# A change to a kernel

A Trainium2 kernel in raw Bass. Each change is traced through the code before it is run; then its result is given, and at the end why.

## The inputs

The reference program's inputs, by name, type and shape:

~~~text
x: float32 [50000, 128]
src: int32 [12500]
dst: int32 [12500]
edge_type_16: int32 [12500]
edge_weight: float32 [12500]
L0_gnn_pool_w: float32 [128, 128]
L0_gnn_pool_b: float32 [128]
L0_gnn_ln_pool_g: float32 [128]
L0_gnn_ln_pool_b: float32 [128]
L0_gnn_final_w: float32 [256, 128]
L0_gnn_final_b: float32 [128]
L0_gnn_ln_final_g: float32 [128]
L0_gnn_ln_final_b: float32 [128]
L0_gnn_coeff_raw: float32 []
L1_gnn_weight: float32 [9, 128, 128]
L1_gnn_comp: float32 [16, 8]
L1_gnn_bias: float32 [128]
~~~

## The kernel

This version passes the check below. Parts that the changes do not touch are left out, as marked.

~~~python
from contextlib import ExitStack
import concourse.bass as bass
from concourse import mybir
P = 128
CH = 4
SRC = CH
NB = 8
REL = 16
PARTS = 3
LN_EPS = 1e-5
SKIP = 1 << 20
SLOTS = 4
UNROLL = 2 * SLOTS
TYPE_TILES = 2 * SLOTS
PAIR = 2
# ... lines 16 to 23 left out
def need(eng, sem, count):
    if isinstance(count, int) and count <= 0:
        return
    eng.wait_ge(sem, count)
class Chain:
    def __init__(self, eng, sem):
        self.eng, self.sem, self.count, self.base = eng, sem, 0, 0
    def mark(self, ins):
        ins.then_inc(self.sem, 1)
        self.count += 1
        return self.count
    def need(self, at):
        self.eng.wait_ge(self.sem, self.base + at)
    def link(self, ins):
        self.need(self.mark(ins))
def run_steps(eng, plan, step, chain=None, marks=()):
    marks = list(marks)
    for first, last, unrolled in plan:
        if not unrolled:
            for s in range(first, last + 1):
                step(0, s)
            continue
        assert first % SLOTS == 0 and unrolled % SLOTS == 0 and (last - first + 1) % unrolled == 0
        loops = (last - first + 1) // unrolled
        with eng.Fori(0, loops) as i:
            if chain:
                before, base, per_pass = chain.count, chain.base, unrolled * marks.pop(0)
                chain.base = i * per_pass + base
            for c in range(first, first + unrolled):
                step(i * (unrolled // SLOTS), c)
        if chain:
            assert chain.count - before == per_pass, ("marks in a pass", chain.count - before)
            chain.base = base + (loops - 1) * per_pass
def gnn_kernel(nc, x, src_cols, dst_cols, dst_next_cols, dst_rows, dst_prev_rows, type_line,
               weight_cols, pool_w, pool_b, ln_pool_g, ln_pool_b, final_w, final_b, ln_final_g, ln_final_b,
               coeff_raw, weight, comp, bias, out):
    N, D = x.shape
    TILES = src_cols.shape[1]
    EP = TILES * P
    ROWS = CH * P
    DENSE = -(-N // ROWS)
    TAIL = (N - (DENSE - 1) * ROWS) // CH
    EDGE = -(-TILES // CH)
    GROUPS = DENSE + EDGE
    LAST_TILES = TILES - (EDGE - 1) * CH
# ... lines 69 to 75 stand in the diff
    PLAN_A = [(0, LOOP_A - 1, 0), (LOOP_A, LOOP_A_END - 1, UNROLL), (LOOP_A_END, LOOP_E - 1, 0),
              (LOOP_E, LOOP_E_END - 1, SLOTS), (LOOP_E_END, LAST_A, 0)]
# ... lines 78 to 81 left out
    x1_table = nc.dram_tensor("x1_table", [N, D], F32).ap()
    mask_line = nc.dram_tensor("mask_line", [1, TILES * P], U8).ap()
    x_dst_table = nc.dram_tensor("x_dst_table", [P, TILES * D], F32).ap()
    with ExitStack() as ctx:
        def sb(name, shape, dt=F32):
            return ctx.enter_context(nc.sbuf_tensor(name, shape, dt))
        def sem(name):
            return ctx.enter_context(nc.semaphore(name))
# ... lines 90 to 99 stand in the diff
        comp_rest = sb("comp_rest", [PARTS * REL, 2, NB])
        comp_rep = sb("comp_rep", [PARTS * REL, NB, P], BF16)
        part_mask = sb("part_mask", [P, 2, PARTS])
        rel_id = sb("rel_id", [PARTS * REL, 1])
        one = sb("one", [P, 1])
        ones_sq = sb("ones_sq", [P, P])
        soft = sb("soft", [P, 7])
        src_i = sb("src_i", [P, TILES], I32)
# ... lines 108 to 111 left out
        e_scale = sb("e_scale", [P, TILES])
        e_weight = sb("e_weight", [P, TILES])
        inv_deg = sb("inv_deg", [P, TILES])
        same_prev = sb("same_prev", [P, EP], U8)
# ... lines 116 to 119 left out
        carry_col = sb("carry_col", [TILES, 1])
        same_rows = sb("same_rows", [TILES, P], U8)
# ... lines 122 to 140 stand in the diff
        agg_line = agg_all[:, :, :].rearrange("p t d -> p (t d)")
        types = y_root[0:PARTS * REL, 24 * D:24 * D + TYPE_TILES * P].bitcast(I32)
        def bias_rows(k, n):
            return y_root[0:PARTS, (12 + 2 * k) * D:(12 + 2 * k + n) * D].rearrange("p (v d) -> p v d", v=n)
# ... lines 145 to 149 left out
        y_rows = agg_now[:, 1, :, :].rearrange("p (b t) d -> p b t d", b=2)
        ps = ctx.enter_context(nc.psum_tensor("ps", [P, 8, 512], F32))
# ... lines 152 to 166 stand in the diff
        def sems(name, n):
            return [sem(f"{name}{j}") for j in range(n)]
        rows_in, dst_in, src_in = sems("rows_in", SLOTS), sems("dst_in", SLOTS), sems("src_in", SLOTS)
        dst_stored = sems("dst_stored", SLOTS)
        x1_stored, x1_scattered, out_stored = sems("x1_stored", 2), sems("x1_scattered", 2), sems("out_stored", 2)
        x1_in, out_scattered = sems("x1_in", SLOTS), sems("out_scattered", SLOTS)
        full = (DENSE - 1) * ROWS
# ... lines 174 to 192 stand in the diff
            assert (c - first) % every == 0
            return SLOTS // every * i + (c - first) // every
        block = ctx.enter_context(nc.Block())
        @block.sync
        def _(sp):
            def load(i, c):
                g, slot = SLOTS * i + c, c % SLOTS
# ... lines 200 to 209 left out
            sp.dma_start(w_raw[:, W_TOP, :], final_w[0:D, :]).then_inc(S["first_in"], 16)
            load(0, 0)
            for tile, ap in ((d_cur, dst_rows), (d_prev, dst_prev_rows)):
                sp.dma_start(tile[:, :], ap).then_inc(S["rows_of_dst_in"], 16)
            sp.dma_start(w_raw[:, W_POOL, :], pool_w).then_inc(S["pool_in"], 16)
# ... lines 215 to 222 stand in the diff
                    sp.dma_start(mask_line.rearrange("o (t e) -> (o t) e", e=P), same_rows[:, :]).then_inc(S["mask_stored"], 16)
                    load(0, 2)
                    sp.wait_ge(S["mask_stored"], 16)
                    sp.dma_start(same_prev[:, :], mask_line.broadcast_to([P, EP])).then_inc(S["masks_in"], 16)
# ... lines 227 to 231 left out
                if is_tile(c, 0):
                    slot = c % SLOTS
                    sp.wait_ge(dst_in[slot], 16 * since(i, c + SLOTS, slot, SLOTS))
                    sp.dma_start(x_dst_table[:, bass.ds(s * D, D)], x_dst[:, slot, :]).then_inc(dst_stored[slot], 16)
# ... lines 236 to 262 stand in the diff
            for tile, ap in ((src_i, src_cols), (dst_i, dst_cols)):
                pool.dma_start(tile[:, :], ap).then_inc(S["index_in"], 16)
            pool.memset(zero[:, :], 0.0).then_inc(S["const_ready"], 1)
            pool.memset(one[:, :], 1.0).then_inc(S["const_ready"], 1)
# ... lines 267 to 276 left out
            last_node = pool.to_reg(N - 1)
            def indirect(*args):
# ... lines 279 to 314 stand in the diff
                    gather_src(t)
# ... lines 316 to 321 stand in the diff
                    if d == 0:
# ... lines 323 to 329 stand in the diff
            for s in range(LAST_A + 1):
                step(s)
            n_even = len([g for g in range(EDGE) if (g + DENSE + 4) % 2 == 0])
            for b, n in ((0, n_even), (1, EDGE - n_even)):
                short = (GROUPS + 3) % 2 == b
                pool.wait_ge(x1_scattered[b], 16 * (n * CH - (CH - LAST_TILES) * short))
            for j in range(2):
                pool.wait_ge(out_stored[j], 16 * (DENSE // 2))
# ... lines 338 to 344 stand in the diff
            def step_c(s):
# ... lines 346 to 359 left out
        def _(pe):
            pe.wait_ge(S["ident_ready"], 1)
            pe.wait_ge(S["const_ready"], N_CONST)
# ... lines 363 to 415 stand in the diff
                    last.then_inc(S["pe_c"], 1)
                if is_group(c, 6):
# ... lines 418 to 426 stand in the diff
                pe.wait_ge(S["deg_dve"], 1)
                pe.matmul(GT[0:1, 0:TILES], seg[:, 1, P - 1:P], ident[0:TILES, 0:TILES], start=True, stop=True)
# ... lines 429 to 449 left out
            def step_c(i, c):
# ... lines 451 to 466 left out
                def coefficients(n):
                    if c < PAIRS:
                        need(pe, S["dve_prod"], PAIR * (s - 1) + n + 1)
                        for m in range(NB):
                            last = pe.matmul(CB[n][:, cols(m, m + 1)], comp_rep[:, m, :],
                                             onehot[:, bass.ds((s * PAIR + n) * P, P)], start=True, stop=True,
                                             skip_group_check=True)
                        last.then_inc(S["pe_cb"], 1)
                coefficients(0)
                if 0 <= c - 3 < PAIRS:
                    pe.wait_ge(S["dve_sum"], s - 2)
                    need(pe, S["dve_y"], s - 3)
                    for n in range(PAIR):
                        last = pe.transpose(ST[:, cols(n, n + 1)], sums[:, 1 - b, n, :], ident[:, :])
# ... lines 481 to 484 left out
        def _(act):
            vectors = (final_b, bias, pool_b, ln_final_g, ln_final_b, ln_pool_g, ln_pool_b)
            def vector_in(v, landed):
# ... lines 488 to 497 stand in the diff
            act.wait_ge(S["soft_act"], 1)
            nc.scalar.activation(soft[:, 3:4], soft[:, 2:3], ACT.Ln, bias=1.0).then_inc(S["soft_act"], 1)
# ... lines 500 to 504 left out
                    act.dma_start(comp_raw[k * REL:(k + 1) * REL, :], comp).then_inc(S["edges_in"], 16)
# ... lines 506 to 558 stand in the diff
                        last = nc.scalar.activation(outb[:, b, m, :], Y[1 - b][:, cols(m, m + 1)], ACT.Copy,
                                                    scale=st[:, 7, ROOT + m:ROOT + m + 1])
                    last.then_inc(S["act_o"], 1)
                elif is_group(c, 7):
# ... lines 563 to 568 stand in the diff
                b = c % 2
# ... lines 570 to 574 left out
                if 0 <= c - 4 < PAIRS:
# ... lines 576 to 581 left out
                    for n in range(PAIR):
                        last = nc.scalar.activation(outb[:, b, PAIR * (c // 2 % 2) + n, :], y_rows[:, b, n, :],
                                                    ACT.Copy, scale=st[:, 7, n:n + 1])
                    last.then_inc(S["act_out"], 1)
            run_steps(act, PLAN_C, step_c)
        @block.vector
# ... lines 588 to 594 stand in the diff
                own.link(dve.tensor_reduce(mean, of, AX_X, ALU.add))
# ... lines 596 to 616 left out
            def split_bias(n):
                whole, less, last = (bias_rows(k, n) for k in range(3))
                high, mid = (bias_halves(k, n) for k in range(2))
                own.link(dve.tensor_copy(high, whole))
                own.link(dve.scalar_tensor_tensor(less, high, part_mask[0:PARTS, 0, 1:2], whole, ALU.mult, ALU.add))
# ... lines 622 to 647 stand in the diff
                              ALU.subtract).then_inc(S["setup_dve"], 1)
# ... lines 649 to 655 stand in the diff
                own.mark(dve.tensor_tensor_scan(run, same, same, 1.0, ALU.mult, ALU.min))
                own.link(dve.tensor_copy(deg, same))
                own.link(dve.memset(deg[:, 0:1], 0.0))
                dve.tensor_tensor_scan(pos, deg, deg, 0.0, ALU.mult, ALU.add).then_inc(S["deg_dve"], 1)
# ... lines 660 to 716 left out
            def one_hot(i, c):
                s = SLOTS * i + c
                n = min(TYPE_TILES, TILES - c) if c + TYPE_TILES > LOOP_A_END else TYPE_TILES
                dve.wait_ge(S["types_in"], 8 * i + 16 * (c // TYPE_TILES + 1))
                dve.tensor_scalar(onehot[:, bass.ds(s * P, n * P)], types[:, 0:n * P], rel_id[:, 0:1], None,
                                  ALU.is_equal).then_inc(S["onehot"], 2)
            beside = {0: runs_in_rows, 1: tile_ends, 2: degrees_and_root, 3: columns_and_ids, 4: root_with_bias,
                      5: bases, GROUPS + 3: basis_coefficients}
            def moments(a, b):
                me, m2e, mo, m2o = (bn[:, a:b, k] for k in (1, 2, 4, 5))
                at = own.mark(dve.tensor_tensor(st[:, 0, a:b], me, mo, ALU.subtract))
                own.mark(dve.scalar_tensor_tensor(st[:, 1, a:b], m2e, D * LN_EPS, m2o, ALU.add, ALU.add))
                return at
            def spread(a, b):
                return own.mark(dve.scalar_tensor_tensor(st[:, 2, a:b], st[:, 0, a:b], 0.25, st[:, 0, a:b],
                                                         ALU.mult, ALU.mult))
# ... lines 733 to 839 stand in the diff
                b = c % 2
# ... lines 841 to 885 left out
def kernel(x, src, dst, edge_type_16, edge_weight, L0_gnn_pool_w, L0_gnn_pool_b, L0_gnn_ln_pool_g,
# ... lines 887 to 892 left out
    N, E = x.shape[0], src.shape[0]
# ... lines 894 to 924 left out
~~~

## The check

Each version is built for the chip and then run in the instruction-level simulator with its race detector on. The run must end, and the outputs must be finite and agree with the reference within bounds. A version can fail by a data race, a semaphore race, a deadlock, NaN or inf, wrong values, a read of memory that it has not written, or a refusal by the build. The simulator fills memory that was never written with NaN and refuses most reads of bytes that still belong to an earlier tile. The race detector takes semaphore waits and drains, with what follows from them, as order. Queue order serves between TensorE's matmuls and transposes, except in the row-tile case below; on another engine it does not order a compute instruction's write after an earlier compute instruction's read, whatever the distance. It also counts as data races, when nothing orders them, two engines on one PSUM bank and 32-partition quadrant, reads included; two matmuls from different row tiles of one tiling mode into one bank and quadrant; and two Pool instructions in which different Q7 cores both read or both write the same 16 partitions, the cores being counted from each operand's start partition. A wait on an engine's compute instruction covers its earlier compute instructions. Most reads of SBUF or PSUM bytes last written under another tensor's name are refused, padding included.

## Change 1, to the kernel above

~~~diff
--- before.py
+++ after.py
@@ -69,7 +69,7 @@
     PAIRS = TILES // PAIR
     assert DENSE == TILES and D == P and (N - (DENSE - 1) * ROWS) % CH == 0 and TILES % PAIR == 0
     LAST_A = GROUPS + 6
-    LOOP_A = 2 * SLOTS
+    LOOP_A = 3 * SLOTS
     LOOP_A_END = LOOP_A + (DENSE - 2 - LOOP_A) // UNROLL * UNROLL
     LOOP_E = -(-(DENSE + 7) // SLOTS) * SLOTS
     LOOP_E_END = LOOP_E + (GROUPS - 1 - LOOP_E) // SLOTS * SLOTS
@@ -90,10 +90,11 @@
         ident = sb("ident", [P, P])
         part_id = sb("part_id", [P, 1])
         row_mean = sb("row_mean", [P, 16])
-        w_cen = sb("w_cen", [P, 13, D])
+        w_cen = sb("w_cen", [P, 12, D])
         vec_raw = sb("vec_raw", [P, 7, D])
         vec_cen = sb("vec_cen", [P, 3, D])
-        bias3 = sb("bias3", [PARTS, 2, CH * D], BF16)
+        bias3 = sb("bias3", [PARTS, CH * D], BF16)
+        pool_bias3 = sb("pool_bias3", [PARTS, D], BF16)
         ones3 = sb("ones3", [PARTS, P], BF16)
         comp_raw = sb("comp_raw", [PARTS * REL, NB])
         comp_split = sb("comp_split", [PARTS * REL, PARTS, NB], BF16)
@@ -122,19 +123,18 @@
         rows = sb("rows", [P, SLOTS, CH + 1, D])
         x_dst = sb("x_dst", [P, SLOTS, D])
         xT = sb("xT", [P, 2, CH + 1, D])
-        hp = sb("hp", [P, D])
         pooled = sb("pooled", [P, 2, D])
         work = sb("work", [P, 8 * CH, D])
         agg_now = sb("agg_now", [P, 2, CH, D])
         outb = sb("outb", [P, 2, CH, D])
         junk = sb("junk", [P, 2, CH, D], BF16)
-        bn = sb("bn", [P, 2 * CH + 1, 6])
+        bn = sb("bn", [P, CH + 1, 6])
         st = sb("st", [P, 8, 3 * CH + 1])
-        ysq = sb("ysq", [P, 2, CH])
+        squares = sb("squares", [P, 2, 2 * CH])
         agg_all = sb("agg_all", [P, EDGE * CH, D])
         y_root = sb("y_root", [P, EDGE * CH * D])
         w_raw = y_root[:, 0:12 * D].rearrange("p (w d) -> p w d", w=12)
-        zero = hp
+        zero = pooled[:, 0, :]
         x1 = work[:, 0:2 * CH, :].rearrange("p (b c) d -> p b c d", b=2)
         x1T = work[:, 2 * CH:4 * CH, :].rearrange("p (b c) d -> p b c d", b=2)
         hn = work[:, 4 * CH:8 * CH, :].rearrange("p (b c) d -> p b c d", b=4)
@@ -152,15 +152,14 @@
         def banks(a, n):
             return ps[:, a:a + n, :].rearrange("p b n -> p (b n)")
         XT, H = banks(0, 2), [banks(2, 1), banks(3, 1)]
-        HD, HG = H
-        VT, HE, PT = banks(4, 1), ps[:, 5, 0:D], ps[:, 5, D:2 * D]
+        VT, HE, PT = banks(4, 1), [ps[:, 5, 0:D], ps[:, 5, D:2 * D]], ps[:, 5, 2 * D:3 * D]
         Y = [banks(6, 1), banks(7, 1)]
         CB = [banks(0, 2), banks(2, 2)]
         GT, MT, ST = banks(4, 1), [banks(5, 1), banks(6, 1)], banks(7, 1)
         names = ("first_in", "pool_in", "rest_in", "coeff_in", "e_weight_in", "vectors_in", "bases_in", "rows_of_dst_in", "index_in", "edges_in", "mask_made", "mask_stored",
                  "masks_in", "types_in", "onehot", "comp_ready", "const_ready", "ident_ready", "scat_ready",
-                 "setup_dve", "bases_dve", "soft_dve", "soft_act", "pe_a", "act_a", "pe_b", "pe_bg", "pe_e", "dve_h", "dve_q", "act_q", "dve_m",
-                 "dve_t", "dve_te", "pool_b", "pool_p", "dve_v", "act_x", "pool_x", "pe_c", "pe_cp", "act_c", "dve_scan", "pe_d",
+                 "setup_dve", "bases_dve", "soft_dve", "soft_act", "pe_a", "act_a", "pe_b", "pe_e", "act_h", "dve_q", "act_q", "dve_m",
+                 "dve_t", "dve_te", "pool_b", "pool_p", "pool_e", "e_ready", "dve_v", "dve_x", "pe_c", "pe_cp", "act_c", "dve_scan", "pe_d",
                  "act_y", "act_o", "dve_own", "deg_dve", "deg_pe", "root_centred", "col_sums", "root_ready", "c_own", "pe_g", "act_g",
                  "pe_cb", "dve_prod", "pe_m", "dve_y", "dve_sum", "pe_s", "dve_r", "act_r", "act_out")
         S = {n: sem(n) for n in names}
@@ -174,19 +173,17 @@
         x_groups, x1_groups, out_groups = (
             t[0:full, :].rearrange("(g p c) d -> g p (c d)", p=P, c=CH) for t in (x, x1_table, out))
         x_tail, x1_tail, out_tail = (t[full:N, :].rearrange("(p c) d -> p (c d)", c=CH) for t in (x, x1_table, out))
-        W_TOP, W_POOL, W_BOT, W_ROOT, W_BASE, W_GAM = 0, 1, 2, 3, 4, 12
+        W_TOP, W_POOL, W_BOT, W_ROOT, W_BASE = 0, 1, 2, 3, 4
         GAM_F, BET_F, GAM_P, BET_P = 3, 4, 5, 6
         N_CONST = 7
         TYPE_PARTS = -(-TILES // TYPE_TILES)
-        RES, ROOT = CH + 1, 2 * CH + 1
+        EDG, RES, TOP, ROOT = 0, 1, CH + 1, 2 * CH + 1
         def cols(a, b):
             return slice(a * D, b * D)
         def is_group(c, k):
             return 0 <= c - k < GROUPS
         def is_dense(c, k):
             return 0 <= c - k < DENSE
-        def pool_shares(c, k):
-            return is_dense(c, k)
         def is_tile(c, k):
             return 0 <= c - k < TILES
         def since(i, c, first, every):
@@ -215,8 +212,7 @@
             def step(i, c):
                 s = SLOTS * i + c
                 b = c % 2
-                if is_group(c, -1) and c + 1 < DENSE - 1 and c != 1:
-                    need(sp, S["dve_v"], s - 2)
+                if is_group(c, -1) and c + 1 < SLOTS and c != 1:
                     load(i, c + 1)
                 if c == 0:
                     sp.wait_ge(S["mask_made"], 1)
@@ -236,27 +232,26 @@
                 if c + 1 in (DENSE, DENSE + 2):
                     for j in range(SLOTS):
                         sp.wait_ge(dst_stored[j], 16 * (len(range(j, TILES, SLOTS)) - (c + 1 == DENSE)))
-                if is_group(c, -1) and c + 1 >= DENSE - 1:
-                    need(sp, S["dve_v"], s - 2)
+                if is_group(c, -1) and c + 1 >= SLOTS:
+                    sp.wait_ge(S["dve_v"], s - 2)
                     load(i, c + 1)
                 if c % TYPE_TILES == 0 and is_tile(c, 0):
                     n = min(TYPE_TILES, TILES - c) if c + TYPE_TILES > LOOP_A_END else TYPE_TILES
                     need(sp, S["onehot"], s // SLOTS if isinstance(s, int) else i + c // SLOTS)
                     sp.dma_start(types[:, 0:n * P], type_line[:, bass.ds(s * P, n * P)]
                                  .broadcast_to([PARTS * REL, n * P])).then_inc(S["types_in"], 16)
-                if is_dense(c, 4):
-                    sp.wait_ge(S["act_x"], s - 3)
-                    sp.wait_ge(S["pool_x"], s - 3)
-                    b_ = x1[:, b, :, :].rearrange("p c d -> p (c d)")
-                    tail = c - 4 == DENSE - 1
-                    sp.dma_start(x1_tail if tail else x1_groups[s - 4], b_[0:TAIL] if tail else b_) \
-                        .then_inc(x1_stored[b], 16)
                 if is_dense(c, 7):
                     sp.wait_ge(S["act_o"], s - 6)
                     b_ = outb[:, b, :, :].rearrange("p c d -> p (c d)")
                     tail = c - 7 == DENSE - 1
                     sp.dma_start(out_tail if tail else out_groups[s - 7], b_[0:TAIL] if tail else b_) \
                         .then_inc(out_stored[b], 16)
+                if is_dense(c, 4):
+                    sp.wait_ge(S["dve_x"], s - 3)
+                    b_ = x1[:, b, :, :].rearrange("p c d -> p (c d)")
+                    tail = c - 4 == DENSE - 1
+                    sp.dma_start(x1_tail if tail else x1_groups[s - 4], b_[0:TAIL] if tail else b_) \
+                        .then_inc(x1_stored[b], 16)
             run_steps(sp, PLAN_A, step)
         @block.gpsimd
         def _(pool):
@@ -279,36 +274,26 @@
                 return pool.indirect_dma_start(*args, bounds_check=last_node, oob_is_err=False)
             def by(columns, t):
                 return bass.IndirectOffsetOnAxis(ap=columns[:, t:t + 1].bitcast(U32), axis=0)
+            def gather(rows_of, table, columns, t):
+                return pool.indirect_dma_start(rows_of, None, table, by(columns, t))
             def gather_src(t):
                 slot = t % SLOTS
-                indirect(rows[:, slot, SRC, :], None, x[:, :], by(src_i, t)).then_inc(src_in[slot], 16)
+                gather(rows[:, slot, SRC, :], x[:, :], src_i, t).then_inc(src_in[slot], 16)
             def gather_dst(t):
                 slot = t % SLOTS
                 indirect(x_dst[:, slot, :], None, x[:, :], by(dst_i, t)).then_inc(dst_in[slot], 16)
+            def scale_src(t):
+                slot = t % SLOTS
+                pool.wait_ge(src_in[slot], 16 * (t // SLOTS + 1))
+                r = rows[:, slot, SRC, :]
+                pool.tensor_tensor(r, r, e_scale[:, t:t + 1].broadcast_to([P, D]), ALU.mult).then_inc(S["pool_e"], 1)
             for t in range(2):
                 gather_src(t)
                 gather_dst(t)
+            pool.wait_ge(S["e_ready"], 1)
+            scale_src(0)
             def step(s):
                 b = s % 2
-                if pool_shares(s, 4):
-                    pool.wait_ge(S["dve_m"], s - 3)
-                    need(pool, S["pe_c"], s - 5)
-                    if is_dense(s, 6):
-                        pool.wait_ge(x1_stored[b], 16 * since(0, s, 4 + b, 2))
-                    pool.tensor_scalar(x1[:, b, CH - 1, :], hn[:, (s - 4) % SLOTS, CH - 1, :],
-                                       st[:, 7, ROOT - 1:ROOT], st[:, 3, CH - 1:CH], ALU.mult, ALU.add) \
-                        .then_inc(S["pool_x"], 1)
-                if s == 1:
-                    pool.wait_ge(S["vectors_in"], 16 * 3)
-                if is_tile(s, 1):
-                    pool.wait_ge(S["dve_te"], s)
-                    q = pooled[:, b, :]
-                    pool.tensor_tensor(q, q, vec_raw[:, BET_P, :], ALU.add).then_inc(S["pool_p"], 1)
-                if is_dense(s, 1):
-                    pool.wait_ge(S["dve_t"], s)
-                    h = hn[:, (s - 1) % SLOTS, :, :]
-                    pool.tensor_tensor(h, h, vec_raw[:, BET_F:BET_F + 1, :].broadcast_to([P, CH, D]),
-                                       ALU.add).then_inc(S["pool_b"], 1)
                 if is_tile(s, -2):
                     t = s + 2
                     need(pool, S["pe_a"], s - 1)
@@ -316,6 +301,19 @@
                     if t >= SLOTS:
                         pool.wait_ge(dst_stored[t % SLOTS], 16 * since(0, t, t % SLOTS, SLOTS))
                     gather_dst(t)
+                if is_tile(s, -1):
+                    scale_src(s + 1)
+                if s == 2:
+                    pool.wait_ge(S["vectors_in"], 16 * 4)
+                if is_dense(s, 2):
+                    pool.wait_ge(S["dve_t"], s - 1)
+                    h = hn[:, (s - 2) % SLOTS, :, :]
+                    pool.tensor_tensor(h, h, vec_raw[:, BET_F:BET_F + 1, :].broadcast_to([P, CH, D]),
+                                       ALU.add).then_inc(S["pool_b"], 1)
+                if is_tile(s, 2):
+                    pool.wait_ge(S["dve_te"], s - 1)
+                    q = pooled[:, b, :]
+                    pool.tensor_tensor(q, q, vec_raw[:, BET_P, :], ALU.add).then_inc(S["pool_p"], 1)
                 if is_group(s, 4) and not is_dense(s, 4):
                     d = s - 4 - DENSE
                     n = LAST_TILES if s - 4 == GROUPS - 1 else CH
@@ -323,7 +321,7 @@
                         pool.wait_ge(S["scat_ready"], 1)
                         for j in range(2):
                             pool.wait_ge(x1_stored[j], 16 * (DENSE // 2))
-                    pool.wait_ge(S["act_x"], s - 3)
+                    pool.wait_ge(S["dve_x"], s - 3)
                     for m in range(n):
                         indirect(x1_table[:, :], by(scat_i, d * CH + m), x1[:, b, m, :], None) \
                             .then_inc(x1_scattered[b], 16)
@@ -338,7 +336,7 @@
             def gather_x1(q):
                 slot = q % SLOTS
                 for n in range(PAIR):
-                    indirect(rows[:, slot, n, :], None, x1_table[:, :], by(src_i, q * PAIR + n)) \
+                    gather(rows[:, slot, n, :], x1_table[:, :], src_i, q * PAIR + n) \
                         .then_inc(x1_in[slot], 16)
             for q in range(2):
                 gather_x1(q)
@@ -363,53 +361,33 @@
             def step(i, c):
                 s = SLOTS * i + c
                 slot, b = c % SLOTS, c % 2
-                def dense_products(bank, bias_row, w, edge):
-                    pe.matmul(bank, ones3[:, :], bias3[:, bias_row, :], start=True, stop=False,
-                              skip_group_check=True)
-                    for m in range(CH):
-                        last = pe.matmul(bank[:, cols(m, m + 1)], xT[:, 1 - b, m, :], w_cen[:, w, :],
-                                         start=False, stop=not edge, skip_group_check=True)
-                        if edge:
-                            last = pe.matmul(bank[:, cols(m, m + 1)], agg_now[:, 1 - b, m, :],
-                                             w_cen[:, W_BOT, :], start=False, stop=True, skip_group_check=True)
-                    return last
-                if c == 1:
-                    pe.wait_ge(S["setup_dve"], 1)
-                if is_dense(c, 1):
-                    pe.wait_ge(S["act_a"], s)
-                    need(pe, S["dve_h"], s - 1)
-                    dense_products(HD, 0, W_TOP, 0).then_inc(S["pe_b"], 1)
-                elif is_group(c, 1):
-                    pe.wait_ge(S["act_a"], s)
-                    pe.wait_ge(S["dve_h"], DENSE)
-                    pe.wait_ge(S["dve_t"], s - 2)
-                    dense_products(H[1 - b], 0, W_TOP, True).then_inc(S["pe_b"], 1)
-                if is_tile(c, 2):
-                    pe.wait_ge(S["pool_p"], s - 1)
-                    need(pe, S["dve_scan"], s - 2)
+                if is_tile(c, 3):
+                    pe.wait_ge(S["pool_p"], s - 2)
+                    need(pe, S["dve_scan"], s - 3)
                     pe.transpose(PT, pooled[:, 1 - b, :], ident[:, :]).then_inc(S["pe_cp"], 1)
                 if c == 1:
                     pe.wait_ge(S["setup_dve"], 2)
+                if is_group(c, 1):
+                    pe.wait_ge(S["act_a"], s)
                 if is_tile(c, 1):
-                    pe.matmul(HE, xT[:, 1 - b, SRC, :], w_cen[:, W_POOL, :],
-                              start=True, stop=True).then_inc(S["pe_e"], 1)
-                if is_dense(c, 1):
-                    need(pe, S["dve_t"], s - 1)
-                    dense_products(HG, 1, W_GAM, 0).then_inc(S["pe_bg"], 1)
-                if is_group(c, 0):
-                    need(pe, S["act_a"], s)
-                    pe.wait_ge(rows_in[slot], 16 * since(i, c + SLOTS, slot, SLOTS))
-                    if is_tile(c, 0):
-                        pe.wait_ge(src_in[slot], 16 * since(i, c + SLOTS, slot, SLOTS))
-                    for m in range(CH + 1 if is_tile(c, 0) else CH):
-                        last = pe.transpose(XT[:, cols(m, m + 1)], rows[:, slot, m, :], ident[:, :])
-                    last.then_inc(S["pe_a"], 1)
+                    need(pe, S["dve_te"], s - 2)
+                    pe.matmul(HE[1 - b], ones3[:, :], pool_bias3[:, :], start=True, stop=False, skip_group_check=True)
+                    pe.matmul(HE[1 - b], xT[:, 1 - b, SRC, :], w_cen[:, W_POOL, :],
+                              start=False, stop=True, skip_group_check=True).then_inc(S["pe_e"], 1)
+                if is_group(c, 1):
+                    need(pe, S["dve_t"], s - 2)
+                    pe.matmul(H[1 - b], ones3[:, :], bias3[:, :], start=True, stop=False, skip_group_check=True)
+                    for m in range(CH):
+                        last = pe.matmul(H[1 - b][:, cols(m, m + 1)], xT[:, 1 - b, m, :], w_cen[:, W_TOP, :],
+                                         start=False, stop=is_dense(c, 1), skip_group_check=True)
+                        if not is_dense(c, 1):
+                            last = pe.matmul(H[1 - b][:, cols(m, m + 1)], agg_now[:, 1 - b, m, :],
+                                             w_cen[:, W_BOT, :], start=False, stop=True, skip_group_check=True)
+                    last.then_inc(S["pe_b"], 1)
                 if c == 5:
                     pe.wait_ge(S["root_ready"], 1)
                 if is_group(c, 5):
-                    pe.wait_ge(S["act_x"], s - 4)
-                    if pool_shares(c, 5):
-                        pe.wait_ge(S["pool_x"], s - 4)
+                    pe.wait_ge(S["dve_x"], s - 4)
                     need(pe, S["act_c"], s - 5)
                     for m in range(CH):
                         last = pe.transpose(VT[:, cols(m, m + 1)], x1[:, 1 - b, m, :], ident[:, :])
@@ -418,9 +396,17 @@
                     pe.wait_ge(S["act_c"], s - 5)
                     need(pe, S["act_o"], s - 7)
                     for m in range(CH):
-                        last = pe.matmul(Y[b][:, cols(m, m + 1)], x1T[:, 1 - b, m, :], w_cen[:, W_ROOT, :],
+                        last = pe.matmul(Y[b][:, cols(m, m + 1)], x1T[:, b, m, :], w_cen[:, W_ROOT, :],
                                          start=True, stop=True, skip_group_check=True)
                     last.then_inc(S["pe_d"], 1)
+                if is_group(c, 0):
+                    need(pe, S["act_a"], s)
+                    pe.wait_ge(rows_in[slot], 16 * since(i, c + SLOTS, slot, SLOTS))
+                    if is_tile(c, 0):
+                        pe.wait_ge(S["pool_e"], s + 1)
+                    for m in range(CH + 1 if is_tile(c, 0) else CH):
+                        last = pe.transpose(XT[:, cols(m, m + 1)], rows[:, slot, m, :], ident[:, :])
+                    last.then_inc(S["pe_a"], 1)
                 if c in beside:
                     beside[c]()
             def ends():
@@ -488,10 +474,9 @@
                 act.dma_start(vec_raw[:, v, :], vectors[v].broadcast_to([P, D])).then_inc(landed, 16)
             act.dma_start(soft[:, 0:1], coeff_raw.broadcast_to([P, 1])).then_inc(S["coeff_in"], 16)
             vector_in(0, S["first_in"])
-            vector_in(GAM_F, S["first_in"])
             vector_in(2, S["pool_in"])
             act.dma_start(e_weight[:, :], weight_cols).then_inc(S["e_weight_in"], 16)
-            for v in (GAM_P, BET_P, BET_F):
+            for v in (GAM_F, GAM_P, BET_P, BET_F):
                 vector_in(v, S["vectors_in"])
             act.wait_ge(S["soft_dve"], 1)
             nc.scalar.activation(soft[:, 2:3], soft[:, 1:2], ACT.Exp, scale=-1.0).then_inc(S["soft_act"], 1)
@@ -506,53 +491,29 @@
             def step(i, c):
                 s = SLOTS * i + c
                 b = c % 2
-                if is_group(c, 0):
-                    act.wait_ge(S["pe_a"], s + 1)
-                    need(act, S["pe_b"], s - 1)
-                    if is_dense(c, 2):
-                        act.wait_ge(S["pe_bg"], s - 1)
-                    n = CH + 1 if is_tile(c, 0) else CH
-                    if not is_dense(c, 0):
-                        act.wait_ge(S["dve_scan"], TILES - 2 if c < DENSE + 2 else TILES)
-                        nc.scalar.copy(agg_now[:, b, :, :], agg_all[:, bass.ds((s - DENSE) * CH, CH), :])
-                    nc.scalar.copy(xT[:, b, 0:n, :].rearrange("p c d -> p (c d)"), XT[:, cols(0, n)]) \
+                if is_group(c, 1):
+                    act.wait_ge(S["pe_a"], s)
+                    need(act, S["pe_b"], s - 2)
+                    n = CH + 1 if is_tile(c, 1) else CH
+                    if not is_dense(c, 1):
+                        act.wait_ge(S["dve_scan"], TILES - 3 if c < DENSE + 3 else TILES)
+                        nc.scalar.copy(agg_now[:, 1 - b, :, :], agg_all[:, bass.ds((s - 1 - DENSE) * CH, CH), :])
+                    nc.scalar.copy(xT[:, 1 - b, 0:n, :].rearrange("p c d -> p (c d)"), XT[:, cols(0, n)]) \
                         .then_inc(S["act_a"], 1)
-                if c == 0:
+                if c == 1:
                     later_loads()
-                if 1 <= c <= GROUPS + 3:
-                    act.wait_ge(S["dve_q"], s)
-                    if is_group(c, 5):
-                        act.wait_ge(S["act_x"], s - 4)
-                    if pool_shares(c, 5):
-                        act.wait_ge(S["pool_x"], s - 4)
+                if is_group(c, 6):
+                    act.wait_ge(S["pe_c"], s - 5)
+                    need(act, S["pe_d"], s - 7)
+                    nc.scalar.activation(x1T[:, b, :, :].rearrange("p c d -> p (c d)"), VT, ACT.Identity,
+                                         bias=one[:, 0:1]).then_inc(S["act_c"], 1)
+                if 2 <= c <= GROUPS + 3:
+                    act.wait_ge(S["dve_q"], s - 1)
                     if is_group(c, 8):
                         act.wait_ge(S["act_o"], s - 7)
                     nc.scalar.activation(st[:, 7, :], st[:, 6, :], ACT.Sqrt).then_inc(S["act_q"], 1)
-                if is_group(c, 5):
-                    act.wait_ge(S["pe_c"], s - 4)
-                    need(act, S["pe_d"], s - 6)
-                    nc.scalar.activation(x1T[:, b, :, :].rearrange("p c d -> p (c d)"), VT, ACT.Identity,
-                                         bias=one[:, 0:1]).then_inc(S["act_c"], 1)
-                if is_group(c, 4):
-                    act.wait_ge(S["dve_m"], s - 3)
-                    need(act, S["pe_c"], s - 5)
-                    if is_dense(c, 6):
-                        act.wait_ge(x1_stored[b], 16 * since(i, c, 4 + b, 2))
-                    elif is_group(c, 6):
-                        act.wait_ge(x1_scattered[b], 16 * CH * since(i, c, DENSE + 4 + (b + DENSE + 4) % 2, 2))
-                    for m in range(CH - pool_shares(c, 4)):
-                        last = nc.scalar.activation(x1[:, b, m, :], hn[:, (c - 4) % SLOTS, m, :], ACT.Identity,
-                                                    bias=st[:, 3, m:m + 1], scale=st[:, 7, RES + m:RES + m + 1])
-                    last.then_inc(S["act_x"], 1)
-                if is_dense(c, 6):
-                    act.wait_ge(S["pe_d"], s - 5)
-                    need(act, S["dve_q"], s - 1)
-                    for m in range(CH):
-                        last = nc.scalar.activation(junk[:, b, m, :], Y[b][:, cols(m, m + 1)], ACT.Square,
-                                                    accum_out=ysq[:, b, m:m + 1])
-                    last.then_inc(S["act_y"], 1)
                 if is_dense(c, 7):
-                    act.wait_ge(S["act_q"], s)
+                    act.wait_ge(S["act_q"], s - 1)
                     if c >= 9:
                         act.wait_ge(out_stored[b], 16 * since(i, c, 8 - b, 2))
                     for m in range(CH):
@@ -563,6 +524,17 @@
                     act.wait_ge(S["pe_d"], s - 6)
                     nc.scalar.copy(y_root[:, bass.ds((s - 7 - DENSE) * CH * D, CH * D)], Y[1 - b]) \
                         .then_inc(S["act_o"], 1)
+                def squared(bank, kind):
+                    for m in range(CH):
+                        last = nc.scalar.activation(junk[:, kind, m, :], bank[:, cols(m, m + 1)], ACT.Square,
+                                                    accum_out=squares[:, b, kind * CH + m:kind * CH + m + 1])
+                    return last
+                if is_group(c, 1):
+                    act.wait_ge(S["pe_b"], s)
+                    squared(H[1 - b], 0).then_inc(S["act_h"], 1)
+                if is_dense(c, 6):
+                    act.wait_ge(S["pe_d"], s - 5)
+                    squared(Y[b], 1).then_inc(S["act_y"], 1)
             run_steps(act, PLAN_A, step)
             def step_c(i, c):
                 s = SLOTS * i + c
@@ -588,7 +560,7 @@
         def _(dve):
             own = Chain(dve, S["dve_own"])
             own.mark(dve.memset(bn[:, :, :], 0.0))
-            own.mark(dve.memset(ysq[:, :, :], 0.0))
+            own.mark(dve.memset(squares[:, :, :], 0.0))
             own.mark(dve.memset(st[:, :, :], 0.0))
             def centre(to, of, mean):
                 n = to.shape[1]
@@ -622,26 +594,22 @@
                 own.link(dve.tensor_copy(mid, less))
                 own.link(dve.scalar_tensor_tensor(last, mid, part_mask[0:PARTS, 0, 2:3], less, ALU.mult, ALU.add))
                 return last
-            def spread_bias(v, row):
-                return dve.tensor_copy(bias3[:, v, :].rearrange("p (c d) -> p c d", c=CH),
-                                       row.broadcast_to([PARTS, CH, D]))
             dve.wait_ge(S["coeff_in"], 16)
             own.link(dve.tensor_scalar(soft[:, 4:5], soft[:, 0:1], -1.0, None, ALU.mult))
             dve.tensor_tensor(soft[:, 1:2], soft[:, 0:1], soft[:, 4:5], ALU.max).then_inc(S["soft_dve"], 1)
-            dve.wait_ge(S["first_in"], 16 * 3)
+            dve.wait_ge(S["first_in"], 16 * 2)
             centre(vec_cen[:, 0:1, :], vec_raw[:, 0:1, :], row_mean[:, 12:13])
             centre(w_cen[:, 0:1, :], w_raw[:, 0:1, :], row_mean[:, 0:1])
-            own.link(dve.tensor_copy(bias_rows(0, 2)[:, 0, :], vec_cen[0:PARTS, 0, :]))
-            own.mark(dve.tensor_tensor(bias_rows(0, 2)[:, 1, :], vec_cen[0:PARTS, 0, :], vec_raw[0:PARTS, GAM_F, :],
-                                       ALU.mult))
-            own.link(dve.tensor_tensor(w_cen[:, W_GAM, :], w_cen[:, W_TOP, :], vec_raw[:, GAM_F, :], ALU.mult))
-            first_bias = split_bias(2)
-            own.mark(spread_bias(0, first_bias[:, 0:1, :]))
-            spread_bias(1, first_bias[:, 1:2, :]).then_inc(S["setup_dve"], 1)
+            own.link(dve.tensor_copy(bias_rows(0, 1)[:, 0, :], vec_cen[0:PARTS, 0, :]))
+            dve.tensor_copy(bias3[:, :].rearrange("p (c d) -> p c d", c=CH), split_bias(1).broadcast_to([PARTS, CH, D])) \
+                .then_inc(S["setup_dve"], 1)
             dve.wait_ge(S["rows_of_dst_in"], 16 * 2)
             dve.tensor_tensor(same_rows[:, :], d_cur[:, :], d_prev[:, :], ALU.is_equal).then_inc(S["mask_made"], 1)
             dve.wait_ge(S["pool_in"], 16 * 2)
             centre(vec_cen[:, 2:3, :], vec_raw[:, 2:3, :], row_mean[:, 14:15])
+            own.need(own.count)
+            own.link(dve.tensor_copy(bias_rows(0, 1)[:, 0, :], vec_cen[0:PARTS, 2, :]))
+            own.mark(dve.tensor_copy(pool_bias3[:, :], split_bias(1)[:, 0, :]))
             own.link(dve.tensor_reduce(row_mean[:, 1:2], w_raw[:, 1:2, :], AX_X, ALU.add))
             own.link(dve.tensor_scalar(row_mean[:, 1:2], row_mean[:, 1:2], 1.0 / D, None, ALU.mult))
             dve.tensor_tensor(w_cen[:, 1:2, :], w_raw[:, 1:2, :], row_mean[:, 1:2].unsqueeze(2).broadcast_to([P, 1, D]),
@@ -649,7 +617,8 @@
             dve.wait_ge(S["soft_act"], 2)
             dve.wait_ge(S["e_weight_in"], 16)
             own.link(dve.tensor_scalar(soft[:, 5:6], soft[:, 0:1], 0.0, soft[:, 3:4], ALU.max, ALU.add))
-            own.link(dve.tensor_scalar(e_scale[:, :], e_weight[:, :], soft[:, 5:6], 1.0, ALU.mult, ALU.add))
+            dve.tensor_scalar(e_scale[:, :], e_weight[:, :], soft[:, 5:6], 1.0, ALU.mult, ALU.add) \
+                .then_inc(S["e_ready"], 1)
             same, pos, run, deg = (seg[:, k, :] for k in (0, 1, 2, 3))
             def runs_in_rows():
                 own.link(dve.tensor_tensor(same, d_cur[:, :], d_prev[:, :], ALU.is_equal))
@@ -733,107 +702,90 @@
             def variance(a, b):
                 return own.mark(dve.scalar_tensor_tensor(st[:, 5, a:b], st[:, 1, a:b], 1.0 / D, st[:, 2, a:b],
                                                          ALU.mult, ALU.add))
-            dve.wait_ge(S["vectors_in"], 16 * 3)
+            dve.wait_ge(S["vectors_in"], 16 * 4)
             def step(i, c):
                 s = SLOTS * i + c
                 b = c % 2
-                if c % TYPE_TILES == SLOTS and is_tile(c, SLOTS):
-                    one_hot(i, c - SLOTS)
-                if is_group(c, 1):
-                    dve.wait_ge(S["pe_b"], s)
-                    bank = HD if is_dense(c, 1) else H[1 - b]
-                    for m in range(CH):
-                        last = own.mark(dve.bn_stats(bn[:, m, :], bank[:, cols(m, m + 1)])) if m < CH - 1 \
-                            else dve.bn_stats(bn[:, m, :], bank[:, cols(m, m + 1)]).then_inc(S["dve_h"], 1)
-                if is_tile(c, 1):
-                    dve.wait_ge(S["pe_e"], s)
-                    hp_at = own.mark(dve.scalar_tensor_tensor(hp[:, :], HE, e_scale[:, bass.ds(s - 1, 1)],
-                                                              vec_cen[:, 2, :], ALU.mult, ALU.add))
-                if is_tile(c, 2):
-                    if c == 2:
-                        dve.wait_ge(S["masks_in"], 16)
-                    dve.wait_ge(S["pe_cp"], s - 1)
-                    need(dve, S["dve_scan"], s - 2)
-                    first = 0.0 if c == 2 else agg_line[:, bass.ds((s - 2) * P - 1, 1)]
-                    dve.tensor_tensor_scan(agg_line[:, bass.ds((s - 2) * P, P)], same_prev[:, bass.ds((s - 2) * P, P)],
-                                           PT, first, ALU.mult, ALU.max).then_inc(S["dve_scan"], 1)
-                if is_tile(c, 1):
-                    own.need(hp_at)
-                    own.mark(dve.bn_stats(bn[:, SRC, :], hp[:, :]))
-                def residual_sum():
-                    h = hn[:, (c - 2) % SLOTS, :, :].rearrange("p c d -> p (c d)")
-                    dve.scalar_tensor_tensor(
-                        h, h, 0.0, rows[:, (c - 2) % SLOTS, 0:CH, :].rearrange("p c d -> p (c d)"),
-                        ALU.max, ALU.add).then_inc(S["dve_v"], 1)
-                stats_at = own.count
-                if is_group(c, 2) and not is_dense(c, 2):
-                    h = hn[:, (c - 2) % SLOTS, :, :]
-                    dve.wait_ge(S["dve_t"], s - 1)
-                    beta_at = own.mark(dve.tensor_tensor(
-                        h, h, vec_raw[:, BET_F:BET_F + 1, :].broadcast_to([P, CH, D]), ALU.add))
-                def residual_stats(a, z):
-                    if is_group(c, 3):
-                        if a == 0:
-                            own.need(before_residual)
-                            dve.wait_ge(S["dve_v"], s - 2)
-                        for m in range(a, z):
-                            own.mark(dve.bn_stats(bn[:, RES + m, :], hn[:, (c - 3) % SLOTS, m, :]))
-                if 1 <= c <= GROUPS + 3:
-                    own.need(stats_at)
-                    if is_group(c, 1):
-                        dve.wait_ge(S["dve_h"], s)
-                    at = moments(0, ROOT)
+                if 2 <= c <= GROUPS + 3:
+                    own.need(own.count)
+                    if is_group(c, 2):
+                        dve.wait_ge(S["act_h"], s - 1)
+                    if is_dense(c, 7):
+                        dve.wait_ge(S["act_y"], s - 6)
                     if is_group(c, 4):
                         need(dve, S["dve_m"], s - 4)
-                        own.mark(dve.tensor_tensor(st[:, 3, RES:ROOT], bn[:, RES:ROOT, 1], bn[:, RES:ROOT, 4],
-                                                   ALU.add))
-                    before_residual = own.count
+                    own.mark(dve.tensor_scalar(st[:, 5, TOP:ROOT + CH], squares[:, 1 - b, :], 1.0 / D, LN_EPS,
+                                               ALU.mult, ALU.add))
+                    at = moments(EDG, TOP)
+                    own.mark(dve.tensor_tensor(st[:, 3, RES:TOP], bn[:, RES:TOP, 1], bn[:, RES:TOP, 4], ALU.add))
+                    read_at = own.count
                     own.need(at)
-                    at = spread(0, ROOT)
-                    if is_dense(c, 7):
-                        dve.wait_ge(S["act_y"], s - 6)
-                        own.mark(dve.tensor_scalar(st[:, 5, ROOT:ROOT + CH], ysq[:, 1 - b, :], 1.0 / D, LN_EPS,
-                                                   ALU.mult, ALU.add))
-                    residual_stats(0, 1)
+                    at = spread(EDG, TOP)
                     own.need(at)
-                    at = variance(0, ROOT)
-                    residual_stats(1, 2)
-                    own.need(at)
-                    n = ROOT + CH if is_dense(c, 7) else ROOT
-                    dve.reciprocal(st[:, 6, 0:n], st[:, 5, 0:n]).then_inc(S["dve_q"], 1)
-                residual_stats(2, CH)
-                if 1 <= c <= GROUPS + 3:
-                    dve.wait_ge(S["act_q"], s)
+                    own.need(variance(EDG, TOP))
+                    dve.reciprocal(st[:, 6, :], st[:, 5, :]).then_inc(S["dve_q"], 1)
+                if is_group(c, 3):
+                    if is_dense(c, 3):
+                        dve.wait_ge(S["pool_b"], s - 2)
+                    h = hn[:, (c - 3) % SLOTS, :, :].rearrange("p c d -> p (c d)")
+                    dve.scalar_tensor_tensor(h, h, 0.0, rows[:, (c - 3) % SLOTS, 0:CH, :].rearrange("p c d -> p (c d)"),
+                                             ALU.max, ALU.add).then_inc(S["dve_v"], 1)
+                    own.need(read_at)
+                    dve.wait_ge(S["dve_v"], s - 2)
+                    for m in range(CH):
+                        own.mark(dve.bn_stats(bn[:, RES + m, :], hn[:, (c - 3) % SLOTS, m, :]))
+                if 2 <= c <= GROUPS + 3:
+                    dve.wait_ge(S["act_q"], s - 1)
                 if is_group(c, 4):
-                    dve.scalar_tensor_tensor(st[:, 3, 0:CH], st[:, 3, RES:ROOT], -0.5, st[:, 7, RES:ROOT],
+                    dve.scalar_tensor_tensor(st[:, 3, TOP:TOP + CH], st[:, 3, RES:TOP], -0.5, st[:, 7, RES:TOP],
                                              ALU.mult, ALU.mult).then_inc(S["dve_m"], 1)
-                if is_tile(c, 1):
-                    need(dve, S["pe_cp"], s - 2)
-                    dve.scalar_tensor_tensor(pooled[:, b, :], hp[:, :], st[:, 7, SRC:SRC + 1],
-                                             vec_raw[:, GAM_P, :], ALU.mult, ALU.mult).then_inc(S["dve_te"], 1)
                 if is_group(c, 2):
-                    if is_dense(c, 2):
-                        dve.wait_ge(S["pool_b"], s - 1)
-                    else:
-                        own.need(beta_at)
-                    residual_sum()
-                if is_group(c, 1):
-                    need(dve, S["act_x"], s - 4)
-                    if is_dense(c, 1):
-                        dve.wait_ge(S["pe_bg"], s)
-                        last = dve.tensor_tensor(
-                            hn[:, (c - 1) % SLOTS, :, :], HG.rearrange("p (c d) -> p c d", c=CH),
-                            st[:, 7, 0:CH].unsqueeze(2).broadcast_to([P, CH, D]), ALU.mult)
-                    for m in range(0 if is_dense(c, 1) else CH):
-                        last = dve.scalar_tensor_tensor(hn[:, (c - 1) % SLOTS, m, :], H[1 - b][:, cols(m, m + 1)],
-                                                        st[:, 7, m:m + 1], vec_raw[:, GAM_F, :],
+                    for m in range(CH):
+                        last = dve.scalar_tensor_tensor(hn[:, (c - 2) % SLOTS, m, :], H[b][:, cols(m, m + 1)],
+                                                        st[:, 7, TOP + m:TOP + m + 1], vec_raw[:, GAM_F, :],
                                                         ALU.mult, ALU.mult)
                         if m < CH - 1:
                             own.mark(last)
                     last.then_inc(S["dve_t"], 1)
+                    if not is_dense(c, 2):
+                        h = hn[:, (c - 2) % SLOTS, :, :]
+                        dve.wait_ge(S["dve_t"], s - 1)
+                        own.mark(dve.tensor_tensor(
+                            h, h, vec_raw[:, BET_F:BET_F + 1, :].broadcast_to([P, CH, D]), ALU.add))
+                if is_tile(c, 2):
+                    need(dve, S["pe_cp"], s - 3)
+                    dve.scalar_tensor_tensor(pooled[:, b, :], HE[b], st[:, 7, EDG:EDG + 1],
+                                             vec_raw[:, GAM_P, :], ALU.mult, ALU.mult).then_inc(S["dve_te"], 1)
+                if is_group(c, 4):
+                    dve.wait_ge(S["dve_m"], s - 3)
+                    need(dve, S["pe_c"], s - 5)
+                    if is_dense(c, 6):
+                        dve.wait_ge(x1_stored[b], 16 * since(i, c, 4 + b, 2))
+                    elif is_group(c, 6):
+                        dve.wait_ge(x1_scattered[b], 16 * CH * since(i, c, DENSE + 4 + (b + DENSE + 4) % 2, 2))
+                    for m in range(CH):
+                        last = dve.tensor_scalar(x1[:, b, m, :], hn[:, (c - 4) % SLOTS, m, :],
+                                                 st[:, 7, RES + m:RES + m + 1], st[:, 3, TOP + m:TOP + m + 1],
+                                                 ALU.mult, ALU.add)
+                        if m < CH - 1:
+                            own.mark(last)
+                    last.then_inc(S["dve_x"], 1)
+                if is_tile(c, 1):
+                    dve.wait_ge(S["pe_e"], s)
+                    own.mark(dve.bn_stats(bn[:, EDG, :], HE[1 - b]))
+                if is_tile(c, 3):
+                    if c == 3:
+                        dve.wait_ge(S["masks_in"], 16)
+                    dve.wait_ge(S["pe_cp"], s - 2)
+                    need(dve, S["dve_scan"], s - 3)
+                    first = 0.0 if c == 3 else agg_line[:, bass.ds((s - 3) * P - 1, 1)]
+                    dve.tensor_tensor_scan(agg_line[:, bass.ds((s - 3) * P, P)], same_prev[:, bass.ds((s - 3) * P, P)],
+                                           PT, first, ALU.mult, ALU.max).then_inc(S["dve_scan"], 1)
+                if c % TYPE_TILES == SLOTS and is_tile(c, SLOTS):
+                    one_hot(i, c - SLOTS)
                 if c in beside:
                     beside[c]()
-            run_steps(dve, PLAN_A, step, own, (15, 16))
+            run_steps(dve, PLAN_A, step, own, (17, 17))
             own = Chain(dve, S["c_own"])
             def step_c(i, c):
                 s = SLOTS * i + c
~~~

### Trace

1. Hunks in order.
- `LOOP_A` goes from 8 to 12.
- `w_cen` loses a row; `bias3` becomes 2-D; `pool_bias3` is new.
- `hp` is removed, `bn` shrinks to 5 rows, `squares` replaces `ysq`, `zero` aliases `pooled[:, 0, :]`.
- PSUM: `HE` becomes two slices of bank 5 (columns 0:128, 128:256); `PT` moves to bank 5, columns 256:384.
- Semaphores: `act_h`, `pool_e`, `e_ready`, `dve_x` added; `pe_bg`, `dve_h`, `act_x`, `pool_x` removed.
- Column constants `EDG, RES, TOP, ROOT = 0, 1, 5, 9`.
- Sync: early loads only for c+1 < 4; the x1 store waits on `dve_x`.
- Pool: `gather` without the `bounds_check` and `oob_is_err` arguments, `scale_src`, beta adds moved to lag 2.
- TensorE: `PT` transpose at lag 3, `HE[1-b]` and `H[1-b]` groups at lag 1, `x1T[:, b]`, XT transposes last.
- ScalarE: xT copy at lag 1, `act_c` at lag 6, `squared` on H and Y.
- VectorE: setup, and a rewritten step with marks (17, 17).

2. Marks per unrolled step, since the builder asserts them. Dense loop, c = 12..19: the `squares` scalar 1, `moments` 2, `st[:, 3, RES:TOP]` 1, `spread` 1, `variance` 1, four `bn_stats` 4, `dve_t` block 3, `dve_x` block 3, `bn_stats` on `HE` 1. Total 17. Edge loop: the non-dense beta add gives 1 and the `HE` stats drop, again 17. `LOOP_A` = 12 is a multiple of 4 and lies past the `beside` keys 0..5. In `one_hot`, 8·i with i = 2·trip gives 16 per trip; at c = 12 the call `one_hot(i, 8)` waits for 32, the second `types` load. The counts agree.

3. Setup counts. `first_in`: `w_raw[W_TOP]` and `vector_in(0)` remain, 32 as waited. `vectors_in`: four vectors, 64. `setup_dve` still gets two increments, and `pool_bias3` is written before the second, which TensorE waits on at c = 1. Space shrinks or barely grows. Closed on those waits.

4. Does the waiting order close into a cycle? TensorE step 0 waits `pool_e >= 1`; Pool's `scale_src(0)` waits `e_ready`, which VectorE raises after `soft_act >= 2` and `e_weight_in`, both issued in ScalarE's setup. TensorE step 1 waits `act_a >= 1`, ScalarE step 1 waits `pe_a >= 1` from TensorE step 0. TensorE step 3 waits `pool_p >= 1`: Pool step 2, which needs `dve_t >= 1` and `dve_te >= 1` from VectorE step 2, which needs `act_h >= 1` (ScalarE step 1) and `act_q >= 1` (ScalarE step 2, after `dve_q >= 1`). Every edge points to an earlier or same step without returning; no cycle in steps 0 to 3.

5. Bank 5 holds `HE[0]`, `HE[1]` and `PT`, all on 128 partitions. The Trainium skill, PSUM — Partial Sum Buffer, states that two engines on one bank and quadrant collide even at disjoint columns. So every TensorE write to bank 5 must be ordered against every VectorE read of it.
TensorE step s: the `PT` transpose (waits `pool_p >= s-2`, `dve_scan >= s-3`), then the `HE[1-b]` matmuls (waits `act_a >= s`, `dve_te >= s-2`), `pe_e` reaching s.
VectorE step s: `scalar_tensor_tensor(pooled[:, b, :], HE[b], ...)` (`dve_te` reaches s-1), `bn_stats(bn[:, EDG, :], HE[1 - b])` after `pe_e >= s`, then the scan of `PT`.

6. Does VectorE's read of `HE[b]` in step s avoid TensorE's write of `HE[1-b]` in step s? Take s = 2: b = 0. TensorE writes `HE[1]` after `act_a >= 2` and `need(pe, dve_te, 0)`, which returns without a wait. VectorE step 2 reads `HE[0]` and raises `dve_te` to 1.
What VectorE has waited for in step 2 before that read, its own chain apart: `act_h >= 1`, `act_q >= 1`, `need(dve, pe_cp, -1)` (skipped). `act_q = 1` is the Sqrt in ScalarE step 2; before it ScalarE waited `pe_a >= 2` (TensorE step 1), `need(pe_b, 0)` and `dve_q >= 1`. ScalarE's `pe_b >= 2` wait comes later in that step, at `squared`. So VectorE knows TensorE only up to step 1.
What TensorE has waited for before its step 2 write, setup and row loads apart: `act_a >= 2`, from ScalarE step 2's first block, which precedes the `dve_q` wait; `pool_e >= 2` from Pool step 0, carrying only `e_ready`; the `beside` waits up to c = 1, tied to VectorE steps 0 and 1. None follows VectorE's step 2 read.
Neither access is ordered before the other. TensorE writes bank 5 columns 128:256 while VectorE reads columns 0:128: a bank conflict in step 2.

7. A second pair, earlier in program order: VectorE step 1 runs `bn_stats(bn[:, EDG, :], HE[0])` after `pe_e >= 1`. TensorE step 2's `HE[1]` write waits on `act_a >= 2` only. ScalarE had waited on no `dve_q` before that copy (the Sqrt starts at c = 2, after it). The bodies of TensorE's `beside` entries are mostly left out, so a wait there could order this pair; the pair in step 6 cannot be ordered that way, as VectorE's step 2 read comes after those blocks and depends on TensorE step 1.

8. Middle trip, s = 13, b = 1. TensorE writes `PT` after `pool_p >= 11` and `dve_scan >= 10` (VectorE step 12), then `HE[0]` after `dve_te >= 11` (step 12). VectorE step 13 reads `HE[1]` after `pe_cp >= 10`, the transpose of step 12, and `act_q >= 12`, whose Sqrt followed `pe_c >= 8` (step 12) and `pe_a >= 13` (step 12). Both TensorE writes of step 13 are again unordered with that read. The conflict repeats on every tile step.

9. Values, should the conflict go unreported. `start=True` on `HE[1-b]` clears bits, not data, so `PT` and the other `HE` survive. Scaling the source rows before the product equals the former `HE * e_scale + bias`. `squares` of centred products give the variance. `x1T[:, b]` is written in ScalarE step s after `pe_c >= s-5` and read by TensorE step s after `act_c >= s-5`; matched. No value fault shows.

10. Remaining places. `squared(..., 0)` rewrites `junk[:, 0]` every step on ScalarE; ScalarE waits `act_q` or `act_o` only from c = 7, though `pe_b >= s` follows `act_a >= s`, a later ScalarE instruction than the previous `squared`, which covers it. `H[1-b]` read by ScalarE in step s, and by VectorE in step s+1 after `act_h >= s`: ordered. `zero` in `pooled[:, 0]` has its readers in left-out lines. `gather` drops the `bounds_check` and `oob_is_err` arguments; the padding of `src_i` is built in left-out lines.

11. Weighing. No printed line gives a build refusal; marks and plan assertions hold. No cycle appears. The bank 5 conflict between TensorE's `HE[1]` group and VectorE's read of `HE[0]` lacks any ordering wait on every schedule from step 2 on, and would be met early, before outputs are compared. The forecast is a data race on PSUM bank 5.

Verdict before the run: it fails with a data race (chance of passing: 4 in 100).

### Result

The version failed with a data race.

~~~text
PsumBankConflict: PSUM bank conflict (core 0): PE WRITE(ps) and the earlier DVE READ(ps) both use PSUM bank 5, partitions 0-31, and nothing orders them: the earlier instruction is DVE instruction #40 and engine PE is only synchronized with DVE instructions through #39.
Prior Instruction I-6375 : DVE BNStats wait:S[pe_e]>=1 out=[dt.float32@bn_set:[[30, 128], [1, 6]]] in=[dt.float32@ps_set+2560:[[4096, 128], [1, 128]]]  update:S[dve_own]++1
Current Instruction I-2352 :  PE Matmult wait:S[act_a]>=2 out=[dt.float32@ps_set+2688:[[4096, 128], [1, 128]]] in=[dt.bfloat16@pool_bias3_set:[[128, 3], [1, 128]], dt.bfloat16@ones3_set:[[128, 3], [1, 128]]] start_tensor_calc=True stop_tensor_calc=False tile_size=(32, 128) tile_position=(0, 0) 
~~~

## Trying a fix

Steps 6 to 8 of the trace found this. DVE instruction #40 is the step 1 `bn_stats` of `HE[0]` (ps+2560, waiting for `pe_e` >= 1); PE's Matmult at ps+2688 opens step 2's `HE[1]` group, knowing DVE only through #39: the pair of step 7.

~~~diff
--- before.py
+++ after.py
@@ -362,4 +362,6 @@
                 s = SLOTS * i + c
                 slot, b = c % SLOTS, c % 2
+                if is_tile(c, 2):
+                    pe.wait_ge(S["dve_te"], s - 1)
                 if is_tile(c, 3):
                     pe.wait_ge(S["pool_p"], s - 2)
~~~

The wait puts TensorE's `PT` and `HE` writes of step s after VectorE's scaling read of `HE[b]` in step s, hence after the previous step's `bn_stats`; `pe_e`, `pe_cp` and `dve_scan` order the rest. The last value awaited is `TILES`, at c = `TILES` + 1, which `dve_te` reaches. The printed waits close no cycle. A deadlock remains possible if a left-out VectorE `beside` block needs a later TensorE step, as does a hidden fault. Chance of passing: 77 in 100.

The patched version passed the check.

The run confirms that the new `dve_te` wait removes the race and that the left-out `beside` blocks cause no deadlock, which the forecast had left open; the patched version was not run on a chip. The patch cures the fault. It gives up the overlap of `HE[1 - b]`'s write with `HE[b]`'s read, so by these waits one slice would serve. From c = 3 on the wait stands just before the first bank 5 write of the step, the `PT` transpose; the `H`, `VT` and `Y` work comes after the bank 5 writes in TensorE's queue in any case.

## Why change 1 failed

The deciding rule is that of the Trainium skill, PSUM — Partial Sum Buffer: two engines on one bank and quadrant need an ordering, whatever the columns. In the original, `pool_p >= s - 1` followed `dve_te` of the previous step and so ordered the `HE` write after VectorE's reads of bank 5. On a chip, by that page, an overlap in time raises `PSUM_COLLISION` and corrupts reads (not run).

The trace in hindsight. The forecast was right, by the right cause. Step 7 named the reported pair but left it open on left-out `beside` lines; the message settles that they do not order it. Step 11 ranked step 6's pair first instead. That pair, and step 8's, are also unordered in the printed code (not run alone); the patched version closes them with `dve_te >= s - 1`.

Step 6 guessed that the `beside` waits are "tied to VectorE steps 0 and 1". TensorE is synchronized only through the instruction before the `bn_stats` that opens VectorE step 1, so no wait reached step 1. Step 10 left `zero` and `gather` on left-out lines; the patched version touches neither and passes. Step 1 has `PT` move to bank 5; it already lay there, at columns 128:256.

To carry over. When a change double-buffers a PSUM result as two column slices of one bank, check that every TensorE write to that bank is ordered against every VectorE or ScalarE access to any slice in the same 32-partition quadrant. Include the first trips, where a `need` with count 0 issues no wait.
